# A change to a kernel

A Trainium2 kernel in raw Bass for eight cores. Each change is traced through the code before it is run; then its result is given, and at the end why.

## The inputs

The reference program's inputs, by name, type and shape, before any split over the cores:

~~~text
x: float32 [8, 128, 256]
ctx_2048: float32 [8, 128, 256]
mask_1xSxS2_ff0: float32 [1, 128, 128]
L0_xattn_Wq: float32 [256, 2048]
L0_xattn_bq: float32 [2048]
L0_xattn_Wk: float32 [256, 512]
L0_xattn_bk: float32 [512]
L0_xattn_Wv: float32 [256, 512]
L0_xattn_bv: float32 [512]
L0_xattn_Wo: float32 [2048, 256]
L0_xattn_qn_w: float32 [128]
L0_xattn_kn_w: float32 [128]
L0_ffn_gate_weight: float32 [32, 256]
L0_ffn_gate_up_proj: float32 [32, 192, 256]
L0_ffn_down_proj: float32 [32, 256, 96]
L1_xattn_wq: float32 [256, 256]
L1_xattn_bq: float32 [256]
L1_xattn_wkv: float32 [512, 256]
L1_xattn_bkv: float32 [512]
L1_xattn_wp: float32 [256, 256]
L1_xattn_bp: float32 [256]
L1_ffn_gate_w: float32 [1024, 256]
L1_ffn_gate_b: float32 [1024]
L1_ffn_val_w: float32 [1024, 256]
L1_ffn_val_b: float32 [1024]
L1_ffn_out_w: float32 [256, 1024]
L1_ffn_out_b: float32 [256]
~~~

## The kernel

This version passes the check below. Parts that the changes do not touch are left out, as marked.

~~~python
from contextlib import ExitStack
import concourse.bass as bass
from concourse import mybir
P = 128
BANK = 512
F32 = mybir.dt.float32
F32R = mybir.dt.float32r
BF16 = mybir.dt.bfloat16
ALU = mybir.AluOpType
ACT = mybir.ActivationFunctionType
AX_X = mybir.AxisListType.X
CORES = 8
B, S, D = 8, 128, 256
KC = D // P
NH0, NKV0, HD0 = 16, 4, 128
GH = NH0 // NKV0
NE, TOPK, INTER = 32, 8, 96
# ... lines 18 to 20 left out
GW = EG * INTER
GT = GW // P
NH1 = 16
HD1 = D // NH1
HC = P // HD1
HB = 4
VW = HD1 + 1
LAST1 = D - HB * HD1
HIDDEN = 4 * D
HALF = HIDDEN // 2
QUARTER = HIDDEN // 4
POOLS = 208
QUADRANT = 32
HP = QUADRANT // HD1
HT = HIDDEN // P
RND = 12582912.0
LN_EPS, RMS_EPS = 1e-5, 1e-6
WGU = 2 * KC * GW
WDN = GT * D
WM = WGU + WDN
LEAD = 4
# ... lines 42 to 48 stand in the diff
    (0, D), (D, D), (2 * D, HIDDEN), (2 * D + HIDDEN, HIDDEN), (2 * D + 2 * HIDDEN, D)))
ROWS = 3 * D + 2 * HIDDEN
K_MADE, K_SQ, K_SUMS, K_NORM, K_SCALED, K_TURNED, K_KEPT = range(1, 8)
SIGNALS = """
x_in ctx_in cols_in mask_in bk_in wk_in wv_in gate_in wkv1_in wqp_in bias1_in wf_in0 wf_in1 wf_in2 out_stored
ident ones bk_zeroed head_mask powers key_scale
# ... lines 55 to 59 left out
k1_made k1_kept v1_made v1_kept v1_ready pair_mask keys1
wqp_scale wqp_ready wqp_turned wqp_kept wp_split units_zeroed
wsum gamma_made gamma_ready wf_raw wf_clipped wf_ready
x3_scale x3_ready x3_turned x3_kept q1_made q1_kept0 q1_kept1 s1 s1_max s1_exp p1_turned p1_kept0 p1_kept1
pv1 o1_made o1_by_127 o_ready o_turned o1_kept out1 x2_biased x3_added
# ... lines 65 to 68 left out
def build(nc, io, out):
    with ExitStack() as ctx:
        room = ctx
        def sb(name, shape, dt=F32):
            return room.enter_context(nc.sbuf_tensor(name, shape, dt))
        psum = ctx.enter_context(nc.psum_tensor("psum", [P, 8 * BANK], F32))
        bank = [psum[:, i * BANK:(i + 1) * BANK] for i in range(8)]
# ... lines 76 to 81 left out
        cols = sb("cols", [P, COLS])
        mask = sb("mask", [P, S])
        gate_t = sb("gate_t", [P, KC, NE])
        wkv1 = sb("wkv1", [P, KC, 2 * D])
        wqp = sb("wqp", [P, 2 * KC, D])
# ... lines 87 to 89 left out
        ident = sb("ident", [P, P])
        ones = sb("ones", [P, P])
# ... lines 92 to 99 left out
        w_scale = sb("w_scale", [P, 2 * KC])
# ... lines 101 to 143 left out
        share = sb("share", [P, TOPK])
        cum = sb("cum", [P, TOPK])
        kept = sb("kept", [P, TOPK])
        left = sb("left", [P, TOPK])
# ... lines 148 to 154 stand in the diff
        amax = sb("amax", [P, 4])
        scale = sb("scale", [P, 4])
        inv = sb("inv", [P, 4])
        low = sb("low", [P, 4])
        whole = sb("whole", [P, D])
        centred = sb("centred", [P, D])
        nmax1 = sb("nmax1", [P, NH1])
        rinv1 = sb("rinv1", [P, NH1])
# ... lines 163 to 169 left out
        v1b = sb("v1b", [P, NH1, VW])
# ... lines 171 to 185 left out
        wdl = sb("wdl", [P, WDN], F32R)
        wgh = sb("wgh", [P, 2, WGU], F32R)
        wgl = sb("wgl", [P, 2, WGU], F32R)
        hh = sb("hh", [P, 2, GW], F32R)
# ... lines 190 to 197 stand in the diff
        wp_hi = sb("wp_hi", [P, KC, D], F32R)
        wp_lo = sb("wp_lo", [P, KC, D], F32R)
        o1_127 = sb("o1_127", [P, D])
        attention1.close()
        room = ctx
        units = sb("units", [P, 3 * QUADRANT])
        units_t = sb("units_t", [3 * QUADRANT, P], F32R)
        gate_b = sb("gate_b", [3 * QUADRANT, HIDDEN], F32R)
# ... lines 206 to 209 left out
        hid_rnd = sb("hid_rnd", [P, HIDDEN])
        hid_t = sb("hid_t", [P, HT, S], BF16)
        y = sb("y", [P, D])
        SA, SB, TURN, QA, QB, PT, OT, ACC = 0, 7, 2, 4, 5, 6, 3, 1
        q_bank = (bank[QA], bank[QB])
        s_bank = (bank[SA], bank[SB])
        gu_bank = ((bank[3], bank[4]), (bank[5], bank[6]), (bank[7], bank[0]))
        p1_bank = (bank[0], bank[3])
        q1_bank = (bank[3], bank[0])
        s1_bank = (bank[4], bank[5], bank[6], bank[7])
        H_BANK = (0, 4, 5, 3)
        turned_quarter = lambda i: by_head(bank[H_BANK[i]][:, 0:QUARTER], QUARTER // P)
        turned_place = lambda i: hid_t[:, i * HT // 4:(i + 1) * HT // 4, :]
        LATE = 6
        block = ctx.enter_context(nc.Block())
        def wait_kept(engine, g):
            if g in SPLIT_DOWN:
                engine.wait_ge(s["h_split"], SPLIT_DOWN.index(g) + 1)
            else:
                engine.wait_ge(s["h_kept"], WHOLE_DOWN.index(g) + 1)
        def turned_bank(g):
            return bank[0] if g >= LEAD and g % 2 == 0 else bank[TURN]
        def down_place(g):
            if g < LEAD:
                return wdh[:, :], wdl[:, :]
            i, half = divmod(g - LEAD, 2)
            at = slice(half * WDN, (half + 1) * WDN)
            return wgh[:, i, at], wgl[:, i, at]
        by_head = lambda a, n: a.rearrange("p (h e) -> p h e", h=n)
        spread = lambda a, n: a.rearrange("p (h o) -> p h o", o=1).broadcast_to([P, a.shape[1], n])
        heads = lambda g: slice(g * GH, (g + 1) * GH)
        @block.sync
        def _(sp):
            sp.dma_start(x[:, :], io["x"]).then_inc(s["x_in"], 16)
            sp.dma_start(wkv0[:, 0], io["wk0"]).then_inc(s["wk_in"], 16)
            for g in range(NKV0):
                sp.dma_start(wq[:, g], io["wq"][g]).then_inc(wq_in[g], 16)
                if g == 0:
                    sp.dma_start(cols[:, :], io["cols"]).then_inc(s["cols_in"], 16)
# ... lines 249 to 253 left out
            sp.dma_start(wkv1[:, :, :], io["wkv1"]).then_inc(s["wkv1_in"], 16)
            sp.dma_start(gate_t[:, :, :], io["gate_t"]).then_inc(s["gate_in"], 16)
            sp.dma_start(wqp[:, :, :], io["wqp"]).then_inc(s["wqp_in"], 16)
# ... lines 257 to 266 left out
        def _(pe):
            def turn(to, src, n, signal):
                for c in range(n):
                    last = nc.tensor.transpose(to[:, c * P:(c + 1) * P], src[:, c * P:(c + 1) * P], ident[:, :])
                last.then_inc(s[signal], 1)
            def keep_clock(n, to):
                for _ in range(n):
                    nc.tensor.matmul(to[:, 0:P], ones[:, :], ones[:, :], start=True, stop=True)
            pe.wait_ge(s["ones"], 1)
            keep_clock(WARM_START, bank[QA])
            pe.wait_ge(s["ident"], 2)
# ... lines 278 to 346 left out
            def keys1():
# ... lines 348 to 387 left out
            def weight_sizes(first, end):
                pe.wait_ge(s["wsum"], end)
                nc.tensor.matmul(bank[SB][:, first:end], ones[:, :], wsum[:, first:end], start=True, stop=True).then_inc(s["gamma_made"], 1)
# ... lines 391 to 410 left out
            def gate_up(g):
# ... lines 412 to 415 left out
                if g == 1:
                    pe.wait_ge(s["v1_kept"], 1)
                    pe.wait_ge(s["wqp_kept"], 2)
                if g == 2:
                    pe.wait_ge(s["gamma_ready"], 1)
                if g >= 3:
                    pe.wait_ge(s["weighed"], g - 2)
                if g >= LEAD:
                    pe.wait_ge(s["x_lo"], 1)
                    for half in range(2):
                        pe.wait_ge(s["wgu_lo"], 2 * (g - LEAD) + half + 1)
                        for c in range(KC):
                            at = slice((half * KC + c) * GW, (half * KC + c + 1) * GW)
                            high, low = wgh[:, g % 2, at], wgl[:, g % 2, at]
                            to = gu_bank[g % 3][half][:, 0:GW]
# ... lines 431 to 435 left out
                for half in range(2):
                    for c in range(KC):
                        at = (half * KC + c) * GW
                        last = nc.tensor.matmul(gu_bank[g % 3][half][:, 0:GW], xn_t[:, 1, c, :], wm[:, g, at:at + GW],
                                                start=c == 0, stop=c == KC - 1)
                last.then_inc(s["gate_up"], 1)
            def turn_hidden(g):
# ... lines 443 to 452 left out
                turn(turned_bank(g), h0[:, g % 3], GT, "h_turned")
            def down(g):
                wait_kept(pe, g)
                to = bank[ACC][:, 0:D]
                if g not in SPLIT_DOWN:
                    for t in range(GT):
                        at = WGU + t * D
                        last = nc.tensor.matmul(to, h0_t[:, g % 2, t * P:(t + 1) * P], wm[:, g, at:at + D],
                                                start=False, stop=g == NG - 1 and t == GT - 1)
                else:
                    pe.wait_ge(s["wdn_lo"], SPLIT_DOWN.index(g) + 1)
                    place = down_place(g)
                    for t in range(GT):
                        high, low = (w[:, t * D:(t + 1) * D] for w in place)
                        h_high, h_low = (h[:, g % 2, t * P:(t + 1) * P] for h in (hh, hl))
                        nc.tensor.matmul(to, h_high, high, start=False, stop=False)
                        nc.tensor.matmul(to, h_high, low, start=False, stop=False)
                        last = nc.tensor.matmul(to, h_low, high, start=False, stop=g == NG - 1 and t == GT - 1)
# ... lines 471 to 478 left out
                down(g)
            for g in range(NG - AHEAD, NG):
                if g + 1 < NG:
                    turn_hidden(g + 1)
# ... lines 483 to 508 stand in the diff
                    pe.wait_ge(s[f"p1_kept{j % 2}"], j // 2)
                for r in range(HB):
                    last = nc.tensor.transpose(p1_bank[j % 2][:, r * S:(r + 1) * S], prob1[:, j * HB + r, :], ident[:, :])
                last.then_inc(s["p1_turned"], 1)
            def attend1(j):
                pe.wait_ge(s[f"p1_kept{j % 2}"], j // 2 + 1)
                if j == 0:
                    pe.wait_ge(s["v1_ready"], 1)
                    pe.wait_ge(s["x2_biased"], 1)
                for r in range(HB):
                    h = j * HB + r
                    to = bank[ACC][:, h * VW:(h + 1) * VW] if j < 3 else bank[LATE][:, r * VW:(r + 1) * VW]
                    last = nc.tensor.matmul(to, p1_t[:, j, r * S:(r + 1) * S],
                                            v1b[:, h, :], start=True, stop=True)
                last.then_inc(s["pv1"], 1)
            for c in range(KC):
                scores1(c)
            keep_clock(WARM_MAXIMA, bank[TURN])
            turn_probs1(0)
            keep_clock(WARM_PROBS, bank[TURN])
            turn_probs1(1)
            attend1(0)
            turn_probs1(2)
# ... lines 532 to 538 stand in the diff
            turn(bank[TURN], whole, KC, "o_turned")
            pe.wait_ge(s["o1_kept"], 1)
            pe.wait_ge(s["wp_split"], 2)
            for part in (wp_hi, wp_lo):
                for c in range(KC):
                    last = nc.tensor.matmul(bank[0][:, 0:D], o1_t[:, c, :], part[:, c, :], start=part is wp_hi and c == 0,
                                            stop=part is wp_lo and c == KC - 1)
            last.then_inc(s["out1"], 1)
            keep_clock(WARM_NORM, bank[5])
            pe.wait_ge(s["x4_ready"], 1)
            turn(bank[TURN], whole, KC, "x4_turned")
            pe.wait_ge(s["x4_kept"], 1)
            pe.wait_ge(s["wf_ready"], 2)
            for half in range(2):
                at = slice(half * HALF, (half + 1) * HALF)
                for c in range(KC):
                    last = nc.tensor.matmul(s1_bank[2 + half], x4_t[:, c, :], w_ffn[:, 1, c * HIDDEN:][:, at],
                                            start=c == 0, stop=c == KC - 1)
                    if half == 0 and c == 0:
                        pe.wait_ge(s["x4_ready"], 2)
                        nc.tensor.transpose(bank[TURN][0:3 * QUADRANT, 0:P], units[:, :], ident[:, :]).then_inc(s["x4_turned"], 1)
                last.then_inc(s["mm_val"], 1)
                for c in range(KC):
                    nc.tensor.matmul(s1_bank[half], x4_t[:, c, :], w_ffn[:, 0, c * HIDDEN:][:, at], start=c == 0, stop=False)
# ... lines 563 to 565 left out
                nc.tensor.matmul(s1_bank[half], units_t[:, :], gate_b[:, at], start=False, stop=True).then_inc(s["mm_gate"], 1)
            keep_clock(WARM_HIDDEN, bank[TURN])
            for quarter, signal, n in ((0, "h_ready0", 1), (3, "h_ready1", 1), (1, "h_ready0", 2), (2, "h_ready0", 2)):
                pe.wait_ge(s[signal], n)
                turn(bank[H_BANK[quarter]], hid_rnd[:, quarter * QUARTER:(quarter + 1) * QUARTER], QUARTER // P, "hid_turned")
            pe.wait_ge(s["wf_ready"], 3)
            for i, (quarter, signal, n) in enumerate(((0, "hid_kept1", 1), (3, "hid_kept0", 1), (1, "hid_kept1", 2), (2, "hid_kept0", 2))):
                pe.wait_ge(s[signal], n)
                for r in range(HT // 4):
                    c = quarter * HT // 4 + r
                    last = nc.tensor.matmul(bank[ACC][:, 0:D], hid_t[:, c, :], w_ffn[:, 2, c * D:(c + 1) * D],
# ... lines 577 to 579 left out
        def _(dve):
            steps = [0]
            def chained(ins):
                steps[0] += 1
                ins.then_inc(s["chain"], 1)
                dve.wait_ge(s["chain"], steps[0])
            def moments(n, src):
# ... lines 587 to 589 left out
            def variance(n):
                i = n - 1
                nc.vector.tensor_scalar(vpe[:, i:i + 1], mv[:, i, 1:2], LN_EPS, None, ALU.add).then_inc(s[f"vpe{n}"], 1)
# ... lines 593 to 596 left out
            def normed_and_quantised(n, src, i, floor):
                a = amax[:, i:i + 1]
                moments(n, src)
                nc.vector.tensor_scalar(low[:, i:i + 1], mv[:, n - 1, 1:2], LN_EPS, floor ** 2, ALU.add, ALU.mult).then_inc(s[f"vpe{n}"], 1)
                ins = nc.vector.tensor_scalar(centred[:, :], src, mv[:, n - 1, 0:1], None, ALU.subtract)
                variance(n)
                chained(ins)
                chained(nc.vector.tensor_reduce(a, centred[:, :], AX_X, ALU.max, apply_absolute_value=True))
                dve.wait_ge(s[f"rstd{n}"], 1)
                chained(nc.vector.tensor_scalar(a, a, 1.0 / 127.0, low[:, i:i + 1], ALU.mult, ALU.max))
                inverse = nc.vector.reciprocal(inv[:, i:i + 1], a)
                if n == 3:
                    dve.wait_ge(s["rstd3"], 2)
                    nc.vector.tensor_scalar(scale[:, i:i + 1], a, rstd[:, n - 1:n], None, ALU.mult).then_inc(s["x3_scale"], 1)
                chained(inverse)
                return nc.vector.tensor_scalar(whole[:, :], centred[:, :], inv[:, i:i + 1], RND, ALU.mult, ALU.add)
            nc.vector.memset(ones[:, :], 1.0).then_inc(s["ones"], 1)
# ... lines 614 to 618 left out
            dve.wait_ge(s["cols_in"], 16)
# ... lines 620 to 622 left out
            nc.vector.tensor_reduce(pair_mask[:, :], head_mask[:, :].rearrange("p (i j) -> p j i", j=HP), AX_X, ALU.add
                                    ).then_inc(s["pair_mask"], 1)
            def key_sums():
                dve.wait_ge(s["keys0"], K_SQ)
                chained(nc.vector.tensor_reduce(k_sum[:, 0, :], by_head(k_sq[:, :], NKV0), AX_X, ALU.add))
                nc.vector.tensor_scalar(k_sum[:, 1, :], k_sum[:, 0, :], HD0 * RMS_EPS, None, ALU.add).then_inc(s["keys0"], 1)
            def scale_keys():
                dve.wait_ge(s["keys0"], K_NORM)
                nc.vector.tensor_tensor(by_head(k_scaled[:, :], NKV0), by_head(bank[SA], NKV0), spread(k_norm[:, :], HD0),
                                        ALU.mult).then_inc(s["keys0"], 1)
            def keep_queries(g):
                dve.wait_ge(s["q_made"], g + 1)
                nc.vector.tensor_tensor(by_head(q_t[:, g, :], GH), by_head(q_bank[g % 2], GH),
                                        spread(cols[:, g * GH:(g + 1) * GH], S), ALU.add).then_inc(s["q_kept"], 1)
            def query_sums(g):
                dve.wait_ge(s["ssq"], g + 1)
                nc.vector.tensor_scalar(q_eps[:, heads(g)], bank[TURN][:, D + g * GH:D + (g + 1) * GH], HD0 * RMS_EPS, None,
                                        ALU.add).then_inc(s["q_eps"], 1)
            def masked_scores(g):
# ... lines 642 to 647 left out
                for r in range(GH):
                    h = g * GH + r
                    last = nc.vector.scalar_tensor_tensor(sc[:, g % 2, r * S:(r + 1) * S], s_bank[g % 2][:, r * S:(r + 1) * S],
                                                          q_norm[:, h:h + 1], mask[:, :], ALU.mult, ALU.add)
                last.then_inc(s["scores_read"], 1)
            def largest_scores(g):
                dve.wait_ge(s["scores_read"], g + 1)
                nc.vector.tensor_reduce(nmax[:, heads(g)], by_head(sc[:, g % 2], GH), AX_X, ALU.max, negate=True
# ... lines 656 to 659 left out
            def scales_of_wqp():
                dve.wait_ge(s["wqp_in"], 16)
                for j in range(2):
                    last = nc.vector.tensor_reduce(w_amax[:, j * KC:(j + 1) * KC], wqp[:, j * KC:(j + 1) * KC, :], AX_X, ALU.max,
                                                   apply_absolute_value=True)
                chained(last)
                chained(nc.vector.tensor_scalar(w_scale[:, :], w_amax[:, :], 1.0 / 127.0, 1e-8, ALU.mult, ALU.max))
                nc.vector.reciprocal(w_inv[:, :], w_scale[:, :]).then_inc(s["wqp_scale"], 1)
            def dequantised_wqp():
                dve.wait_ge(s["wqp_scale"], 1)
# ... lines 670 to 676 stand in the diff
                dve.wait_ge(s["pv"], g + 1)
                if g >= 2:
                    dve.wait_ge(s["y0"], g - 1)
                nc.vector.tensor_scalar(o_t[:, g % 2], bank[OT], cols[:, BV0][:, g:g + 1], None, ALU.add).then_inc(s["o_kept"], 1)
# ... lines 681 to 708 left out
            nc.vector.tensor_tensor(x1[:, :], x[:, :], bank[ACC][:, 0:D], ALU.add).then_inc(s["x1_added"], 1)
# ... lines 710 to 712 left out
            nc.vector.tensor_scalar(xn[:, :], x1[:, :], mv[:, 1, 0:1], None, ALU.subtract).then_inc(s["xn2"], 1)
            nc.vector.tensor_scalar(vpe[:, 1:2], mv[:, 1, 1:2], LN_EPS, None, ALU.add).then_inc(s["vpe2"], 1)
            def gammas(n, at):
                dve.wait_ge(s["gamma_made"], n)
                chained(nc.vector.tensor_scalar(gamma[:, at], bank[SB][:, at], 1.0 / (D * HIDDEN), 1e-5, ALU.mult, ALU.max))
                nc.vector.reciprocal(ginv[:, at], gamma[:, at]).then_inc(s["gamma_ready"], 1)
            def low_x():
                dve.wait_ge(s["x_hi"], 1)
                nc.vector.tensor_tensor(xl[:, :, :], xn_t[:, 1], xh[:, :, :].bitcast(F32), ALU.subtract).then_inc(s["x_lo"], 1)
            gammas(1, slice(0, 2))
# ... lines 723 to 726 left out
            nc.vector.tensor_tensor(r_max[:, :], r_max[:, :], rstd[:, 1:2], ALU.mult).then_inc(s["r_max"], 1)
# ... lines 728 to 748 left out
            def weighed_gate_times_up(g):
# ... lines 750 to 752 left out
                for e in range(EG):
                    at = slice(e * INTER, (e + 1) * INTER)
# ... lines 755 to 757 left out
            def clipped_wf(j):
                dve.wait_ge(s["wf_raw"], j + 1)
                nc.vector.tensor_scalar(wf[:, j, :], wf[:, j, :], RND + 1.0, RND - 1.0, ALU.min, ALU.max).then_inc(s["wf_clipped"], 1)
            def ternary_wf(j):
                dve.wait_ge(s["wf_clipped"], j + 1)
                nc.vector.tensor_scalar(w_ffn[:, j, :], wf[:, j, :], RND, None, ALU.subtract).then_inc(s["wf_ready"], 1)
            def low_gate_up(g, half):
                dve.wait_ge(s["wgu_hi"], 2 * (g - LEAD) + half + 1)
                at = slice(half * WGU // 2, (half + 1) * WGU // 2)
                nc.vector.tensor_tensor(wgl[:, g % 2, at], wm[:, g, at], wgh[:, g % 2, at].bitcast(F32), ALU.subtract
                                        ).then_inc(s["wgu_lo"], 1)
            def low_down(g):
                dve.wait_ge(s["wdn_hi"], SPLIT_DOWN.index(g) + 1)
                high, low = down_place(g)
                nc.vector.tensor_tensor(low, wm[:, g, WGU:], high.bitcast(F32), ALU.subtract).then_inc(s["wdn_lo"], 1)
            def low_hidden(g):
                dve.wait_ge(s["h_hi"], SPLIT_DOWN.index(g) + 1)
                nc.vector.tensor_tensor(hl[:, g % 2, :], turned_bank(g)[:, 0:GW], hh[:, g % 2, :].bitcast(F32), ALU.subtract
# ... lines 776 to 802 left out
            weighed_gate_times_up(7)
            low_down(6)
            low_hidden(6)
            clipped_wf(1)
# ... lines 807 to 822 stand in the diff
            def weighted_values(h, n, sums):
                part = sums[:, 0:n * VW].rearrange("p (h d) -> p h d", h=n)
                chained(nc.vector.reciprocal(rinv1[:, h:h + n], part[:, :, HD1]))
                nc.vector.tensor_tensor(by_head(o1[:, h * HD1:(h + n) * HD1], n), part[:, :, 0:HD1], spread(rinv1[:, h:h + n], HD1),
                                        ALU.mult).then_inc(s["o1_made"], 1)
            largest1(0)
            largest1(1)
            largest1(2)
            keep_probs1(0)
            largest1(3)
            keep_probs1(1)
            ternary_wf(1)
            chained(nc.vector.memset(o1[:, D + 1:], 127.0 * 1e-8))
            keep_probs1(3)
            dve.wait_ge(s["pv1"], 3)
            weighted_values(0, NH1 - HB, bank[ACC])
            dve.wait_ge(s["o1_made"], 1)
            chained(nc.vector.tensor_reduce(o1[:, D:D + 1], o1[:, 0:LAST1], AX_X, ALU.max, apply_absolute_value=True))
            dve.wait_ge(s["pv1"], 4)
            weighted_values(NH1 - HB, HB, bank[LATE])
            dve.wait_ge(s["o1_made"], 2)
            chained(nc.vector.tensor_reduce(amax[:, 1:2], o1[:, LAST1:], AX_X, ALU.max, apply_absolute_value=True))
            chained(nc.vector.reciprocal(inv[:, 1:2], amax[:, 1:2]))
            dve.wait_ge(s["o1_by_127"], 2)
            nc.vector.tensor_scalar(whole[:, :], o1_127[:, :], inv[:, 1:2], RND, ALU.mult, ALU.add).then_inc(s["o_ready"], 1)
            scaled = nc.vector.tensor_scalar(scale[:, 1:2], amax[:, 1:2], 1.0 / 127.0, None, ALU.mult)
# ... lines 849 to 851 left out
            nc.vector.scalar_tensor_tensor(x3[:, :], bank[0][:, 0:D], scale[:, 1:2], x2b[:, :], ALU.mult, ALU.add
                                           ).then_inc(s["x3_added"], 1)
            dve.wait_ge(s["x3_added"], 1)
            normed_and_quantised(4, x3[:, :], 2, 1e-5 / 127.0).then_inc(s["x4_ready"], 1)
            dve.wait_ge(s["rstd4"], 2)
            for j in range(2):
                last = nc.vector.scalar_tensor_tensor(unit[:, j:j + 1], amax[:, 2:3], rstd[:, 3:4], gamma[:, j:j + 1], ALU.mult, ALU.mult)
# ... lines 859 to 862 left out
            for row in range(2):
                nc.vector.tensor_copy(units[:, row * QUADRANT:row * QUADRANT + 1], unit_hi[:, :].bitcast(F32))
            nc.vector.tensor_tensor(units[:, 2 * QUADRANT:2 * QUADRANT + 1], inv_unit[:, :], unit_hi[:, :].bitcast(F32), ALU.subtract
                                    ).then_inc(s["x4_ready"], 1)
            chained(nc.vector.memset(hid[:, HIDDEN + 1:], 1e-5))
            halves = [slice(half * HALF, (half + 1) * HALF) for half in range(2)]
            for half in range(2):
                dve.wait_ge(s["mm_val"], half + 1)
                nc.vector.scalar_tensor_tensor(val[:, halves[half]], bank[6 + half], unit[:, 1:2], bias1[:, BVAL][:, halves[half]],
                                               ALU.mult, ALU.add).then_inc(s["val_biased"], 1)
            def hidden(half):
                dve.wait_ge(s["gate_silu"], half + 1)
                dve.wait_ge(s["val_biased"], half + 1)
                at = slice(half * HALF + POOLS, (half + 1) * HALF)
                nc.vector.tensor_tensor(hid[:, at], gate_s[:, at], val[:, at], ALU.mult).then_inc(s["hid_dve"], 1)
            largest = lambda to, src: nc.vector.tensor_reduce(to, src, AX_X, ALU.max, apply_absolute_value=True)
# ... lines 879 to 881 left out
            first = largest(hid[:, HIDDEN:HIDDEN + 1], hid[:, 0:HALF])
            hidden(1)
            chained(first)
# ... lines 885 to 890 left out
            for at in (slice(0, QUARTER), slice(QUARTER, 3 * QUARTER)):
                nc.vector.tensor_scalar(hid_rnd[:, at], hid_127[:, at], inv[:, 3:4], RND, ALU.mult, ALU.add).then_inc(s["h_ready0"], 1)
            nc.vector.tensor_scalar(unit[:, 2:3], amax[:, 3:4], gamma[:, 2:3], 1.0 / 127.0, ALU.mult, ALU.mult)
            for i, quarter in ((1, 3), (3, 2)):
                dve.wait_ge(s["hid_turned"], i + 1)
                nc.vector.tensor_scalar(turned_place(quarter), turned_quarter(quarter), RND, None, ALU.subtract).then_inc(s["hid_kept0"], 1)
            dve.wait_ge(s["ffn_out"], 1)
            dve.wait_ge(s["x3_biased"], 1)
            nc.vector.scalar_tensor_tensor(y[:, :], bank[ACC][:, 0:D], unit[:, 2:3], x3b[:, :], ALU.mult, ALU.add).then_inc(s["done"], 1)
        @block.scalar
        def _(act):
# ... lines 902 to 904 left out
            act.wait_ge(s["ones"], 1)
            nc.scalar.activation(seen[:, 0:1], ones[:, 0:1], ACT.Exp)
            def keep_x(n):
                act.wait_ge(s[f"x{n}_turned"], 1)
                nc.scalar.activation(xn_t[:, n - 1], by_head(bank[TURN][:, 0:D], KC), ACT.Copy).then_inc(s[f"x{n}_kept"], 1)
            def keep_keys():
                act.wait_ge(s["keys0"], K_TURNED)
                act.wait_ge(s["key_scale"], 1)
                nc.scalar.activation(k_t[:, :], bank[PT], ACT.Copy, scale=key_scale[:, 0:1]).then_inc(s["keys0"], 1)
# ... lines 914 to 918 left out
            def exps(g):
# ... lines 920 to 922 left out
                for r in range(GH):
                    h = g * GH + r
                    last = nc.scalar.activation(prob[:, g % 2, r * S:(r + 1) * S], sc[:, g % 2, r * S:(r + 1) * S], ACT.Exp,
                                                bias=nmax[:, h:h + 1], accum_out=rsum[:, h:h + 1])
                last.then_inc(s["exps"], 1)
            def keep_probs(g):
# ... lines 929 to 931 left out
                nc.scalar.activation(p_t[:, g % 2], bank[PT], ACT.Copy).then_inc(s["p_kept"], 1)
            def keep_out(g):
# ... lines 934 to 936 left out
                nc.scalar.activation(o_t[:, g % 2], bank[OT], ACT.Identity, bias=cols[:, BV0][:, g:g + 1]).then_inc(s["o_kept"], 1)
            keep_x(1)
            act.wait_ge(s["keys0"], K_MADE)
            nc.scalar.activation(k_sq[:, :], bank[SA], ACT.Square).then_inc(s["keys0"], 1)
# ... lines 941 to 944 left out
            act.wait_ge(s["cols_in"], 16)
# ... lines 946 to 949 left out
            nc.scalar.activation(v[:, :], bank[ACC], ACT.Copy).then_inc(s["v_kept"], 1)
# ... lines 951 to 957 left out
            def sizes(j):
                act.wait_ge(s[f"wf_in{j}"], 16)
                act.wait_ge(s["q_made"], NKV0)
                if j == 2:
                    act.wait_ge(s["down"], 1)
                    own, src = wm[:, 0, 0:KC * HIDDEN], wf[:, j, :]
                else:
                    own, src = wq[:, j * KC:(j + 1) * KC], wf[:, j, :].rearrange("p (g c n) -> p g c n", g=KC, c=KC)
                nc.scalar.activation(own, src, ACT.Abs, accum_out=wsum[:, j:j + 1]).then_inc(s["wsum"], 1)
            act.wait_ge(s["k1_made"], 1)
            for c in range(KC):
                last = nc.scalar.activation(k1_t[:, c, :], bank[QA][:, c * S:(c + 1) * S], ACT.Identity, bias=cols[:, BK1][:, c:c + 1])
# ... lines 970 to 972 left out
            act.wait_ge(s["v1_made"], 1)
            nc.scalar.activation(v1[:, :], bank[QB][:, 0:D], ACT.Copy).then_inc(s["v1_kept"], 1)
            keep_x(2)
            act.wait_ge(s["x2_kept"], 1)
# ... lines 977 to 983 stand in the diff
            def silus(g):
                act.wait_ge(s["gate_up"], g + 1)
                if g >= 2:
                    act.wait_ge(s["weighed"], g - 1)
                nc.scalar.activation(silu[:, g % 2, :], gu_bank[g % 3][0][:, 0:GW], ACT.Silu, scale=rstd[:, 1:2]).then_inc(s["silu"], 1)
            def keep_hidden(g):
# ... lines 990 to 992 left out
                if g not in SPLIT_DOWN:
                    nc.scalar.activation(h0_t[:, g % 2, :], turned_bank(g)[:, 0:GW], ACT.Copy).then_inc(s["h_kept"], 1)
                else:
                    nc.scalar.activation(hh[:, g % 2, :], turned_bank(g)[:, 0:GW], ACT.Copy).then_inc(s["h_hi"], 1)
            def high_gate_up(g, half):
# ... lines 998 to 1000 left out
                at = slice(half * WGU // 2, (half + 1) * WGU // 2)
                nc.scalar.activation(wgh[:, g % 2, at], wm[:, g, at], ACT.Copy).then_inc(s["wgu_hi"], 1)
            def high_down(g):
# ... lines 1004 to 1008 left out
                nc.scalar.activation(down_place(g)[0], wm[:, g, WGU:], ACT.Copy).then_inc(s["wdn_hi"], 1)
            def raw_wf(j):
                act.wait_ge(s["gamma_ready"], 2 if j == 2 else 1)
                nc.scalar.activation(wf[:, j, :], wf[:, j, :], ACT.Copy, bias=RND, scale=ginv[:, j:j + 1]).then_inc(s["wf_raw"], 1)
# ... lines 1013 to 1038 left out
            silus(7)
            keep_hidden(5)
            high_down(6)
            keep_hidden(6)
            sizes(2)
# ... lines 1044 to 1060 stand in the diff
            act.wait_ge(s["p1_turned"], 3)
            nc.scalar.activation(p1_t[:, 2, :], p1_bank[0], ACT.Copy).then_inc(s["p1_kept0"], 1)
            act.wait_ge(s["bias1_in"], 16)
            nc.scalar.activation(gate_b[:, :], bias1[0:3 * QUADRANT, BG], ACT.Copy).then_inc(s["gate_b_split"], 1)
            for n, at in ((1, slice(0, LAST1)), (2, slice(LAST1, D))):
                act.wait_ge(s["o1_made"], n)
                nc.scalar.activation(o1_127[:, at], o1[:, at], ACT.Copy, scale=127.0).then_inc(s["o1_by_127"], 1)
            act.wait_ge(s["o_turned"], 1)
            nc.scalar.activation(o1_t[:, :, :], by_head(bank[TURN][:, 0:D], KC), ACT.Copy, bias=-RND).then_inc(s["o1_kept"], 1)
            nc.scalar.activation(seen[:, 1:2], ident[:, 0:1], ACT.Silu)
            act.wait_ge(s["wf_clipped"], 3)
            nc.scalar.activation(w_ffn[:, 2, :], wf[:, 2, :], ACT.Copy, bias=-RND).then_inc(s["wf_ready"], 1)
            act.wait_ge(s["x4_turned"], 1)
            nc.scalar.activation(x4_t[:, :, :], by_head(bank[TURN][:, 0:D], KC), ACT.Copy, bias=-RND).then_inc(s["x4_kept"], 1)
            act.wait_ge(s["x4_turned"], 2)
            nc.scalar.activation(units_t[:, :], bank[TURN][0:3 * QUADRANT, 0:P], ACT.Copy).then_inc(s["x4_kept"], 1)
            for half in range(2):
                act.wait_ge(s["mm_gate"], half + 1)
                nc.scalar.activation(gate_s[:, half * HALF:(half + 1) * HALF], s1_bank[half], ACT.Silu, scale=unit[:, 0:1]
                                     ).then_inc(s["gate_silu"], 1)
            for half in range(2):
                at = slice(half * HALF, (half + 1) * HALF)
                act.wait_ge(s["hid_dve"], half + 1)
                act.wait_ge(s["hid_pool"], half + 1)
                nc.scalar.activation(hid_127[:, at], hid[:, at], ACT.Copy, scale=127.0).then_inc(s["hid_by_127"], 1)
            act.wait_ge(s["h_inv"], 1)
            act.wait_ge(s["hid_by_127"], 2)
            nc.scalar.activation(hid_rnd[:, 3 * QUARTER:], hid_127[:, 3 * QUARTER:], ACT.Copy, bias=RND, scale=inv[:, 3:4]
                                 ).then_inc(s["h_ready1"], 1)
            for i, quarter in ((0, 0), (2, 1)):
                act.wait_ge(s["hid_turned"], i + 1)
                nc.scalar.activation(turned_place(quarter), turned_quarter(quarter), ACT.Copy, bias=-RND).then_inc(s["hid_kept1"], 1)
        @block.gpsimd
        def _(pool):
            nc.gpsimd.memset(ident[:, :], 0.0).then_inc(s["ident"], 1)
            nc.gpsimd.memset(pos_half[:, :], 0.5).then_inc(s["powers"], 1)
            nc.gpsimd.memset(neg_half[:, :], -0.5).then_inc(s["powers"], 1)
            pool.wait_ge(s["ident"], 1)
            nc.gpsimd.affine_select(out=ident[:, :], in_=ident[:, :], compare_op=ALU.not_equal, fill=1.0,
                                    base=0, pattern=[[-1, P]], channel_multiplier=1).then_inc(s["ident"], 1)
# ... lines 1101 to 1106 left out
            nc.gpsimd.memset(head_mask[:, :], float(HD1) ** -0.5).then_inc(s["head_mask"], 1)
            pool.wait_ge(s["head_mask"], 1)
            nc.gpsimd.affine_select(out=head_mask[:, :], in_=head_mask[:, :], compare_op=ALU.is_ge, fill=0.0,
                                    base=0, pattern=[[-HD1, HC]], channel_multiplier=1).then_inc(s["head_mask"], 1)
            pool.wait_ge(s["head_mask"], 2)
            nc.gpsimd.affine_select(out=head_mask[:, :], in_=head_mask[:, :], compare_op=ALU.is_ge, fill=0.0,
                                    base=HD1 - 1, pattern=[[HD1, HC]], channel_multiplier=-1).then_inc(s["head_mask"], 1)
# ... lines 1114 to 1116 left out
            def normed_probs(g):
# ... lines 1118 to 1120 left out
                nc.gpsimd.tensor_tensor(by_head(probn[:, g % 2], GH), by_head(prob[:, g % 2], GH), spread(rinv[:, heads(g)], S),
                                        ALU.mult).then_inc(s["probs"], 1)
# ... lines 1123 to 1127 left out
            normed_probs(0)
            query_norms(3)
            normed_probs(1)
            normed_probs(2)
            normed_probs(3)
# ... lines 1133 to 1138 stand in the diff
                spread_keys(c)
            inverse_std(2)
            pool.wait_ge(s["gate_up"], 1)
            nc.gpsimd.memset(v1b[:, :, HD1:VW], 1.0)
            pool.wait_ge(s["weighed"], NG)
# ... lines 1144 to 1146 left out
            nc.gpsimd.tensor_tensor(v1b[:, :, 0:HD1], by_head(v1[:, :], NH1), by_head(bias1[:, BV1], NH1), ALU.add).then_inc(s["v1_ready"], 1)
            def floor_and_inverse_std(n, i):
                pool.wait_ge(s[f"vpe{n}"], 1)
                nc.gpsimd.tensor_tensor(low[:, i:i + 1], low[:, i:i + 1], pos_half[:, :], ALU.pow).then_inc(s[f"rstd{n}"], 1)
                inverse_std(n, 2)
# ... lines 1152 to 1158 stand in the diff
            nc.gpsimd.tensor_tensor(low_row, bias1[QUADRANT:QUADRANT + 1, BG], low_row.bitcast(F32), ALU.subtract
                                    ).then_inc(s["gate_b_split"], 1)
            pool.wait_ge(s["gate_b_split"], 2)
            floor_and_inverse_std(4, 2)
            pool.wait_ge(s["x4_ready"], 2)
            nc.gpsimd.tensor_tensor(x3b[:, :], x3[:, :], bias1[:, BO], ALU.add).then_inc(s["x3_biased"], 1)
            for half in range(2):
                pool.wait_ge(s["gate_silu"], half + 1)
                pool.wait_ge(s["val_biased"], half + 1)
                at = slice(half * HALF, half * HALF + POOLS)
                nc.gpsimd.tensor_tensor(hid[:, at], gate_s[:, at], val[:, at], ALU.mult).then_inc(s["hid_pool"], 1)
def lay_out(i):
    import numpy as np
    a = {n: np.asarray(w) for n, w in i.items()}
# ... lines 1173 to 1185 stand in the diff
    shared = {
# ... lines 1187 to 1194 stand in the diff
    }
    shared = {f"in_{n}": np.ascontiguousarray(w) for n, w in shared.items()}
    return [{**shared, "in_x": np.ascontiguousarray(a["x"][b]), "in_ctx_t": np.ascontiguousarray(chunked(a["ctx_2048"][b].T))}
            for b in range(CORES)]
def kernel(**inputs):
    import numpy as np
# ... lines 1201 to 1208 left out
    return np.stack([r.results[b]["out"] for b in range(CORES)])
~~~

## The check

Each version is built for the chip and then run in the instruction-level simulator with its race detector on. The run must end, and the outputs must be finite and agree with the reference within bounds. A version can fail by a data race, a semaphore race, a deadlock, NaN or inf, wrong values, a read of memory that it has not written, or a refusal by the build. The simulator fills memory that was never written with NaN and refuses most reads of bytes that still belong to an earlier tile.

## Change 1, to the kernel above

~~~diff
--- before.py
+++ after.py
@@ -42,7 +42,7 @@
 AHEAD = 3
 SPLIT_DOWN = (1, 3, 4, 5, 6)
 WHOLE_DOWN = tuple(g for g in range(NG) if g not in SPLIT_DOWN)
-WARM_START, WARM_KEYS, WARM_QUERY, WARM_MAXIMA, WARM_NORM, WARM_PROBS, WARM_LAST, WARM_OUT, WARM_HIDDEN = 11, 1, 12, 6, 15, 2, 1, 6, 15
+WARM_START, WARM_KEYS, WARM_QUERY, WARM_MAXIMA, WARM_NORM, WARM_PROBS, WARM_OUT, WARM_HIDDEN = 11, 1, 6, 6, 15, 2, 6, 15
 BQ0, BV0, QN, KN, BQ1, BK1 = (slice(a, a + n) for a, n in ((0, NH0), (16, NKV0), (20, 1), (21, 1), (22, KC), (24, KC)))
 COLS = 26
 BV1, BP, BG, BVAL, BO = (slice(a, a + n) for a, n in (
@@ -148,7 +148,9 @@
         find = sb("find", [P, TOPK])
         comb = sb("comb", [P, NE])
         kd = sb("kd", [P, KC, HP, S])
-        wqp_t = sb("wqp_t", [P, 2, KC, D])
+        wq_whole = sb("wq_whole", [P, KC, D], BF16)
+        wp_t = sb("wp_t", [P, KC, D])
+        q1_bias = sb("q1_bias", [P, KC, S])
         gamma = sb("gamma", [P, 3])
         ginv = sb("ginv", [P, 3])
         w_ffn = sb("w_ffn", [P, 3, KC * HIDDEN], BF16)
@@ -190,8 +192,9 @@
         hl = sb("hl", [P, 2, GW], F32R)
         split.close()
         room = attention1
-        x_dq = sb("x_dq", [P, D])
-        x3_t = sb("x3_t", [P, KC, S])
+        diag = sb("diag", [P, S])
+        token_scale = sb("token_scale", [P, S])
+        x3_t = sb("x3_t", [P, KC, S], BF16)
         q1_t = sb("q1_t", [P, KC, S])
         prob1 = sb("prob1", [P, NH1, S])
         p1_t = sb("p1_t", [P, 4, HB * S])
@@ -483,26 +486,30 @@
                 down(g)
                 if g == NG - 2:
                     weight_sizes(2, 3)
-            keep_clock(WARM_QUERY, bank[5])
+            quadrant = lambda j: slice(j * QUADRANT, (j + 1) * QUADRANT)
+            place = lambda j, c: s1_bank[j][:, c * HP * S:(c + 1) * HP * S]
+            pe.wait_ge(s["keys1"], KC)
+            pe.wait_ge(s["gamma_ready"], 2)
+            for c in range(KC):
+                for j in range(4):
+                    nc.tensor.matmul(place(j, c), q1_bias[quadrant(j), c, :], kd[quadrant(j), c, :, :], start=c == 0, stop=False)
+            keep_clock(WARM_QUERY, bank[TURN])
             pe.wait_ge(s["x3_ready"], 1)
-            turn(bank[TURN], x_dq, KC, "x3_turned")
+            turn(bank[TURN], whole, KC, "x3_turned")
             pe.wait_ge(s["x3_kept"], 1)
+            nc.tensor.matmul(bank[0][:, S:2 * S], ones[:, :], diag[:, :], start=True, stop=True).then_inc(s["x3_turned"], 1)
+            pe.wait_ge(s["x3_kept"], 2)
             pe.wait_ge(s["wqp_kept"], 2)
             for j in range(KC):
                 for c in range(KC):
-                    last = nc.tensor.matmul(q1_bank[j][:, 0:S], wqp_t[:, 0, c, j * P:(j + 1) * P], x3_t[:, c, :],
+                    last = nc.tensor.matmul(q1_bank[j][:, 0:S], wq_whole[:, c, j * P:(j + 1) * P], x3_t[:, c, :],
                                             start=c == 0, stop=c == KC - 1)
                 last.then_inc(s["q1_made"], 1)
             def scores1(c):
                 pe.wait_ge(s[f"q1_kept{c}"], 1)
-                pe.wait_ge(s["keys1"], c + 1)
-                pe.wait_ge(s["gamma_ready"], 2)
                 for j in range(4):
-                    rows = slice(j * QUADRANT, (j + 1) * QUADRANT)
-                    last = nc.tensor.matmul(s1_bank[j][:, c * HP * S:(c + 1) * HP * S], q1_t[rows, c, :], kd[rows, c, :, :],
-                                            start=True, stop=True)
-                    if c == KC - 1:
-                        last.then_inc(s["s1"], 1)
+                    last = nc.tensor.matmul(place(j, c), q1_t[quadrant(j), c, :], kd[quadrant(j), c, :, :], start=False, stop=c == KC - 1)
+                last.then_inc(s["s1"], 1)
             def turn_probs1(j):
                 pe.wait_ge(s["s1_exp"], j + 1)
                 if j >= 2:
@@ -532,7 +539,6 @@
             attend1(1)
             turn_probs1(3)
             attend1(2)
-            keep_clock(WARM_LAST, bank[TURN])
             attend1(3)
             keep_clock(WARM_OUT, bank[5])
             pe.wait_ge(s["o_ready"], 1)
@@ -670,7 +676,9 @@
                 for r in range(2 * KC):
                     last = nc.vector.tensor_scalar(wqp[:, r, :], wqp[:, r, :], w_inv[:, r:r + 1], RND, ALU.mult, ALU.add)
                 chained(last)
-                for r in range(2 * KC):
+                for r in range(KC):
+                    nc.vector.tensor_scalar(wqp[:, r, :], wqp[:, r, :], RND, None, ALU.subtract)
+                for r in range(KC, 2 * KC):
                     last = nc.vector.tensor_scalar(wqp[:, r, :], wqp[:, r, :], RND, w_scale[:, r:r + 1], ALU.subtract, ALU.mult)
                 last.then_inc(s["wqp_ready"], 1)
             def keep_out(g):
@@ -807,16 +815,20 @@
             gammas(2, slice(2, 3))
             dve.wait_ge(s["down"], NG)
             x2 = bank[ACC][:, 0:D]
-            chained(normed_and_quantised(3, x2, 0, 1e-8))
-            dve.wait_ge(s["x3_scale"], 1)
-            nc.vector.tensor_scalar(x_dq[:, :], whole[:, :], RND, scale[:, 0:1], ALU.subtract, ALU.mult).then_inc(s["x3_ready"], 1)
+            normed_and_quantised(3, x2, 0, 1e-8).then_inc(s["x3_ready"], 1)
             nc.vector.tensor_tensor(x2b[:, :], x2, bias1[:, BP], ALU.add).then_inc(s["x2_biased"], 1)
-            dve.wait_ge(s["q1_made"], 2)
-            nc.vector.tensor_scalar(q1_t[:, 1, :], q1_bank[1][:, 0:S], cols[:, BQ1][:, 1:2], None, ALU.add).then_inc(s["q1_kept1"], 1)
-            def largest1(j):
-                dve.wait_ge(s["s1"], j + 1)
-                nc.vector.tensor_reduce(nmax1[:, j * HB:(j + 1) * HB], by_head(s1_bank[j], HB), AX_X, ALU.max, negate=True
-                                        ).then_inc(s["s1_max"], 1)
+            dve.wait_ge(s["x3_turned"], 2)
+            chained(nc.vector.tensor_copy(token_scale[:, :], bank[0][:, S:2 * S]))
+            for c in range(KC):
+                dve.wait_ge(s["q1_made"], c + 1)
+                nc.vector.scalar_tensor_tensor(q1_t[:, c, :], q1_bank[c][:, 0:S], w_scale[:, c:c + 1], token_scale[:, :],
+                                               ALU.mult, ALU.mult).then_inc(s[f"q1_kept{c}"], 1)
+            def largest1(n):
+                c, pair = divmod(n, 2)
+                dve.wait_ge(s["s1"], c + 1)
+                four = psum[:, 4 * BANK:8 * BANK].rearrange("p (j c i k) -> p j c i k", j=4, c=KC, i=HP)[:, 2 * pair:2 * pair + 2, c]
+                nc.vector.tensor_reduce(nmax1[:, n * HB:(n + 1) * HB].rearrange("p (j i) -> p j i", j=2), four, AX_X, ALU.max,
+                                        negate=True).then_inc(s["s1_max"], 1)
             def keep_probs1(j):
                 dve.wait_ge(s["p1_turned"], j + 1)
                 nc.vector.tensor_copy(p1_t[:, j, :], p1_bank[j % 2]).then_inc(s[f"p1_kept{j % 2}"], 1)
@@ -977,7 +989,7 @@
             nc.scalar.activation(xh[:, :, :], xn_t[:, 1], ACT.Copy).then_inc(s["x_hi"], 1)
             for j in range(2):
                 act.wait_ge(s["wqp_turned"], j + 1)
-                nc.scalar.activation(wqp_t[:, j], by_head(bank[(SA, PT)[j]], KC), ACT.Copy).then_inc(s["wqp_kept"], 1)
+                nc.scalar.activation((wq_whole, wp_t)[j][:, :, :], by_head(bank[(SA, PT)[j]], KC), ACT.Copy).then_inc(s["wqp_kept"], 1)
             act.wait_ge(s["r_max"], 1)
             nc.scalar.activation(r_ex[:, :], bank[TURN][:, D:D + NE], ACT.Exp, bias=r_max[:, 0:1], scale=rstd[:, 1:2], accum_out=r_sum[:, 0:1]
                                  ).then_inc(s["ex"], 1)
@@ -1044,17 +1056,19 @@
             keep_hidden(7)
             nc.scalar.activation(seen[:, 0:1], ident[:, 0:1], ACT.Exp)
             act.wait_ge(s["down"], NG)
-            nc.scalar.activation(wp_hi[:, :, :], wqp_t[:, 1], ACT.Copy).then_inc(s["wp_split"], 1)
+            nc.scalar.activation(wp_hi[:, :, :], wp_t[:, :, :], ACT.Copy).then_inc(s["wp_split"], 1)
             raw_wf(2)
+            act.wait_ge(s["x3_scale"], 1)
+            nc.scalar.activation(diag[:, :], ident[:, :], ACT.Copy, scale=scale[:, 0:1]).then_inc(s["x3_kept"], 1)
             act.wait_ge(s["x3_turned"], 1)
-            nc.scalar.activation(x3_t[:, :, :], by_head(bank[TURN][:, 0:D], KC), ACT.Copy).then_inc(s["x3_kept"], 1)
-            act.wait_ge(s["q1_made"], 1)
-            nc.scalar.activation(q1_t[:, 0, :], q1_bank[0][:, 0:S], ACT.Identity, bias=cols[:, BQ1][:, 0:1]).then_inc(s["q1_kept0"], 1)
-            def exps1(j):
-                act.wait_ge(s["s1_max"], j + 1)
+            nc.scalar.activation(x3_t[:, :, :], by_head(bank[TURN][:, 0:D], KC), ACT.Copy, bias=-RND).then_inc(s["x3_kept"], 1)
+            def exps1(n):
+                act.wait_ge(s["s1_max"], n + 1)
+                c, pair = divmod(n, 2)
                 for r in range(HB):
-                    h = j * HB + r
-                    last = nc.scalar.activation(prob1[:, h, :], s1_bank[j][:, r * S:(r + 1) * S], ACT.Exp, bias=nmax1[:, h:h + 1])
+                    h = n * HB + r
+                    at = (c * HP + r % HP) * S
+                    last = nc.scalar.activation(prob1[:, h, :], s1_bank[2 * pair + r // HP][:, at:at + S], ACT.Exp, bias=nmax1[:, h:h + 1])
                 last.then_inc(s["s1_exp"], 1)
             for j in range(4):
                 exps1(j)
@@ -1133,6 +1147,8 @@
             def spread_keys(c):
                 keys = k1_t[:, c, :].rearrange("p (o e) -> p o e", o=1).broadcast_to([P, HP, S])
                 nc.gpsimd.tensor_tensor(kd[:, c], keys, spread(pair_mask[:, :], S), ALU.mult).then_inc(s["keys1"], 1)
+            pool.wait_ge(s["cols_in"], 16)
+            nc.gpsimd.tensor_copy(q1_bias[:, :, :], spread(cols[:, BQ1], S))
             pool.wait_ge(s["pair_mask"], 1)
             pool.wait_ge(s["k1_kept"], 1)
             for c in range(KC):
@@ -1152,7 +1168,7 @@
             floor_and_inverse_std(3, 0)
             pool.wait_ge(s["x3_ready"], 1)
             pool.wait_ge(s["wp_split"], 1)
-            nc.gpsimd.tensor_tensor(wp_lo[:, :, :], wqp_t[:, 1], wp_hi[:, :, :].bitcast(F32), ALU.subtract).then_inc(s["wp_split"], 1)
+            nc.gpsimd.tensor_tensor(wp_lo[:, :, :], wp_t[:, :, :], wp_hi[:, :, :].bitcast(F32), ALU.subtract).then_inc(s["wp_split"], 1)
             pool.wait_ge(s["wp_split"], 2)
             pool.wait_ge(s["gate_b_split"], 1)
             low_row = gate_b[QUADRANT:QUADRANT + 1, :]
@@ -1173,13 +1189,10 @@
     def chunked(w):
         return w.reshape(-1, P, w.shape[1]).transpose(1, 0, 2)
     wq = chunked(a["L0_xattn_Wq"]).reshape(P, KC, NKV0, GH * HD0).transpose(2, 0, 1, 3)
-    c, p = np.divmod(np.arange(D), P)
-    own = (HB * (p // QUADRANT) + HP * c + p % QUADRANT // HD1) * HD1 + p % HD1
-    wkv1 = np.concatenate([a["L1_xattn_wkv"][:D][own], a["L1_xattn_wkv"][D:]])
     cols = np.concatenate([
         a["L0_xattn_bq"].reshape(NH0, HD0).T, a["L0_xattn_bv"].reshape(NKV0, HD0).T,
         a["L0_xattn_qn_w"][:, None], a["L0_xattn_kn_w"][:, None],
-        a["L1_xattn_bq"][own].reshape(KC, P).T, a["L1_xattn_bkv"][:D][own].reshape(KC, P).T], axis=1)
+        a["L1_xattn_bq"].reshape(KC, P).T, a["L1_xattn_bkv"][:D].reshape(KC, P).T], axis=1)
     gu = a["L0_ffn_gate_up_proj"]
     inner = [w.reshape(NG, GW, KC, P).transpose(0, 3, 2, 1).reshape(NG, P, KC * GW) for w in (gu[:, :INTER], gu[:, INTER:])]
     down = a["L0_ffn_down_proj"].transpose(0, 2, 1).reshape(NG, GT, P, D).transpose(0, 2, 1, 3).reshape(NG, P, GT * D)
@@ -1187,8 +1200,8 @@
         "wk0": chunked(a["L0_xattn_Wk"]), "wv0": chunked(a["L0_xattn_Wv"]), "wq": wq, "wo": chunked(a["L0_xattn_Wo"]),
         "bk": a["L0_xattn_bk"][None], "cols": cols, "mask": a["mask_1xSxS2_ff0"][0],
         "gate_t": chunked(a["L0_ffn_gate_weight"].T), "wm": np.concatenate([*inner, down], axis=2),
-        "wkv1": chunked(wkv1.T),
-        "wqp": np.concatenate([w.reshape(KC, P, D) for w in (a["L1_xattn_wq"][own], a["L1_xattn_wp"])]).transpose(1, 0, 2),
+        "wkv1": chunked(a["L1_xattn_wkv"].T),
+        "wqp": np.concatenate([w.reshape(KC, P, D) for w in (a["L1_xattn_wq"], a["L1_xattn_wp"])]).transpose(1, 0, 2),
         "gate_w": chunked(a["L1_ffn_gate_w"].T).reshape(P, -1), "val_w": chunked(a["L1_ffn_val_w"].T).reshape(P, -1),
         "out_w": chunked(a["L1_ffn_out_w"].T).reshape(P, -1),
         "bias1": np.concatenate([a["L1_xattn_bkv"][D:], a["L1_xattn_bp"], a["L1_ffn_gate_b"], a["L1_ffn_val_b"], a["L1_ffn_out_b"]]),
~~~

### Trace

**Step 1. The hunks in order.**
- Constants: `WARM_LAST` goes, `WARM_QUERY` becomes 6.
- Buffers: `wqp_t` becomes `wq_whole` (BF16) and `wp_t`; `q1_bias` is new.
- attention1 buffers: `x_dq` becomes `diag` and `token_scale`; `x3_t` becomes BF16.
- PE: bias matmuls into banks 4 to 7; `whole` is turned; `ones` by `diag` goes into bank 0 columns S:2S; q1 uses whole numbers; `scores1` accumulates and increments `s1` once per c.
- PE: the `WARM_LAST` keep_clock goes.
- DVE: rows r < KC of `wqp` stay unscaled; `x3_ready` moves; `token_scale`, both `q1_t` writes and `largest1` by c and pair.
- ACT: turned weights to two buffers; `diag`; `x3_t` with -RND; `exps1` reads two banks for each n.
- Pool: `q1_bias`; `wp_lo` from `wp_t`.
- Host: the permutation `own` goes.

**Step 2. Space and names.** `wqp_t` took 4096 B per partition; `wq_whole` 1024, `wp_t` 2048 and `q1_bias` 1024 add to 4096. In attention1, 512+512+512 replaces 1024+1024. There is no growth. `WARM_LAST` had one printed use, which is removed.

**Step 3. Is the weight arithmetic the same?** `wqp[p, r, :]` is output feature r*128+p. q1 block c has output features on its partitions, so `w_scale[:, c:c+1]` is the right factor. Integers up to 127 are exact in BF16. The second rounding loop follows `chained(last)`, and its own last instruction carries `wqp_ready`. The values agree.

**Step 4. Token scale.** `diag` has scale[p] on its diagonal, and `ones.T @ diag` gives scale[s] in column s on every partition. `scale[:, 0:1]` is signalled by `x3_scale`, for which ACT waits. `x3_kept` reaches 1 by `diag` and 2 by `x3_t`, both on ACT in that order. PE waits for 1 before reading `diag` and for 2 before reading `x3_t`. No cycle: ACT needs `x3_turned` 1, which the turn of `whole` gives before PE waits for `x3_kept`.

**Step 5. Bias.** `spread(cols[:, BQ1], S)` is [128, 2, 128], the shape of `q1_bias`. The Pool copy carries no increment. Does `keys1` cover it? Each Q7 core takes its instructions in FIFO order, and a later instruction completes only when all eight are done, so `keys1` at 2 covers the copy. PE waits for `keys1` KC.

**Step 6. Accumulation flags.** For c = 0, start=True clears the bits of each of banks 4 to 7 on all quadrants, since M is 128. For c = 1, start=False finds clear bits at columns 256:512 and overwrites them. `scores1(0)` and `scores1(1)` then add. `keep_clock` between them writes bank 2 only. Different row tiles go to different banks. The sums are right.

**Step 7. Earlier users of banks 4 to 7.** `gate_up(7)` used banks 5 and 6, `gate_up(6)` banks 3 and 4. `down(7)` waits for its kept hidden values, made from the weighed product, though the first lines of `turn_hidden` are left out. Bank 7 column 2 holds the weight size; `gammas(2, ...)` reads it before `gamma_ready` 2, and PE waits for that. This closes.

**Step 8. Head order.** Natural feature c*128 + j*32 + i*16 is head 8c + 2j + i. `exps1(n)` with n = 2c + pair and r = 2(j - 2*pair) + i gives 4n + r = 8c + 2j + i. First, n = 0, r = 3: bank 4+1, column (0+1)*128, head 3. Middle, n = 2, r = 0: c = 1, bank 4, column 256, head 8. Last, n = 3, r = 3: bank 7, column 384, head 15. `nmax1` is filled in the same (j, i) order. Dropping `own` from all the q and k arrays fits this.

**Step 9. Bank 0 during q1.** PE: `matmul(bank[0][:, S:2 * S], ...)` increments `x3_turned` to 2. DVE waits for 2 and runs `tensor_copy(token_scale, bank[0][:, S:2 * S])`. What holds PE's j = 1 matmuls, which write `q1_bank[1][:, 0:S]`, also bank 0? PE waits only for `x3_kept` 2 and `wqp_kept` 2, both given by ACT and neither downstream of the DVE copy. So a PE write and a DVE read of bank 0 on all quadrants are unordered. The bytes are disjoint and start=True leaves the data alone, so the values would survive. The Trainium skill's PSUM page says, however, that disjoint columns of one bank × quadrant still collide and raise an error.

**Step 10. Banks 4 to 7 during scores.** DVE: q1_t[:, 0] gives `q1_kept0`, then q1_t[:, 1] gives `q1_kept1`, then `largest1(0)` waits for `s1` >= 1. PE: `scores1(0)` writes columns 0:256 of banks 4 to 7 and increments `s1` to 1; `scores1(1)` needs only `q1_kept1`, given before `largest1(0)` begins. So DVE reads banks 4 and 5, columns 0:256, while PE may write columns 256:512 of the same banks. Is there a wait from `s1_max` back to PE? None is printed between the two calls: `for c in range(KC): scores1(c)`. `q1_kept1` costs one short DVE instruction, whereas `scores1(0)` is four fp32 matmuls of 256 columns, so PE most likely goes straight on and the accesses overlap in time. The earlier code raised `s1` only at `c == KC - 1`, when each bank was complete.

**Step 11. ACT against DVE.** `exps1(0)` starts at `s1_max` 1 and reads banks 4 and 5 at c = 0. DVE goes on to `largest1(1)` (banks 6 and 7) and then `largest1(2)`, reading banks 4 and 5 at c = 1. Nothing orders `largest1(2)` after `exps1(0)`. `exps1(0)` can also overlap `scores1(1)`. The PSUM page names read against read as a collision too. The former `largest1(j)` and `exps1(j)` had one bank for each j.

**Step 12. The rest.** `turn_probs1(0)` writes bank 0 after `s1_exp` 1, so after both q1 reads. `whole` is rewritten for `o_ready` only after `pv1`, behind the turn. `wp_lo` waits for `wp_split` 1 and reads `wp_t`, covered by PE's and ACT's earlier waits. `scalar_tensor_tensor` has one PSUM tensor input, which is legal. The attention1 buffers allocated after `split.close()` are first written after `down` NG.

**Step 13. Weighing.** Values, space, waits and coverage hold. What remains includes unordered access by two engines to one PSUM bank: bank 0 between the `token_scale` copy and q1 for j = 1, then banks 4 to 7 between the c = 0 maxima and `scores1(1)`, then ACT against DVE and against PE's `scores1(1)`. The missing order in the first two is certain from the printed waits. The first met is bank 0. No bytes overlap, so a detector that looked only at bytes would let it through; the check is expected to count bank conflicts. The forecast is a data race by PSUM bank conflict.

Verdict before the run: it fails with a data race (chance of passing: 36 in 100).

### Result

The version failed with a data race.

~~~text
PsumBankConflict: PSUM bank conflict (core 0): PE WRITE(psum) and the earlier DVE READ(psum) both use PSUM bank 0, partitions 0-31, and nothing orders them: the earlier instruction is DVE instruction #156 and engine PE is only synchronized with DVE instructions through #154.
Prior Instruction I-950 : DVE TensorCopy wait:S[x3_turned]>=2 out=[dt.float32@token_scale_set:[[128, 128], [1, 128]]] in=[dt.float32@psum_set+128:[[4096, 128], [1, 128]]]  update:S[chain]++1
Current Instruction I-522 :  PE Matmult out=[dt.float32@psum_set:[[4096, 128], [1, 128]]] in=[dt.bfloat16@x3_t_set:[[256, 128], [1, 128]], dt.bfloat16@wq_whole_set+128:[[512, 128], [1, 128]]] start_tensor_calc=True stop_tensor_calc=False tile_size=(128, 128) tile_position=(0, 0) 
~~~

## Trying a fix

Step 9 found this fault: DVE's earlier I-950 is the `token_scale` copy, PE's current I-522 the j = 1, c = 0 q1 matmul on bank 0. Steps 10 and 11 name the same slip on banks 4 to 7. PE must await the copy, and readers must await complete scores and alternate.

~~~diff
--- before.py
+++ after.py
@@ -502,4 +502,6 @@
             pe.wait_ge(s["wqp_kept"], 2)
             for j in range(KC):
+                if j == 1:
+                    pe.wait_ge(s["x3_turned"], 3)
                 for c in range(KC):
                     last = nc.tensor.matmul(q1_bank[j][:, 0:S], wq_whole[:, c, j * P:(j + 1) * P], x3_t[:, c, :],
@@ -819,5 +821,6 @@
             nc.vector.tensor_tensor(x2b[:, :], x2, bias1[:, BP], ALU.add).then_inc(s["x2_biased"], 1)
             dve.wait_ge(s["x3_turned"], 2)
-            chained(nc.vector.tensor_copy(token_scale[:, :], bank[0][:, S:2 * S]))
+            nc.vector.tensor_copy(token_scale[:, :], bank[0][:, S:2 * S]).then_inc(s["x3_turned"], 1)
+            dve.wait_ge(s["x3_turned"], 3)
             for c in range(KC):
                 dve.wait_ge(s["q1_made"], c + 1)
@@ -826,5 +829,7 @@
             def largest1(n):
                 c, pair = divmod(n, 2)
-                dve.wait_ge(s["s1"], c + 1)
+                dve.wait_ge(s["s1"], KC)
+                if c == 1:
+                    dve.wait_ge(s["s1_exp"], pair + 1)
                 four = psum[:, 4 * BANK:8 * BANK].rearrange("p (j c i k) -> p j c i k", j=4, c=KC, i=HP)[:, 2 * pair:2 * pair + 2, c]
                 nc.vector.tensor_reduce(nmax1[:, n * HB:(n + 1) * HB].rearrange("p (j i) -> p j i", j=2), four, AX_X, ALU.max,
~~~

The third `x3_turned` increment follows the copy, so PE writes bank 0 only afterwards. `s1` at KC ends all score writes before any read; `s1_exp` 1 and 2 hold `largest1(2)` and `largest1(3)` behind `exps1(0)` and `exps1(1)`. No wait closes a cycle: those exponentials need only `s1_max` 1 and 2. A left-out use of `x3_turned`, or the c = 0 groups read without a stop flag, could still fail; both seem less likely than a pass. Chance of passing: 83 in 100.

The patched version passed the check.

The run confirms that ordering q1 for j = 1 behind the copy clears the message and that the new waits form no deadlock; the patched version was not run on a chip. The patch cures the fault. It gives up overlap of the copy with q1 for j = 1, of the c = 0 maxima with `scores1(1)`, and of the c = 1 maxima with the c = 0 exponentials on the same banks. No run tested the `s1` and `s1_exp` waits alone, and they rest on steps 10 and 11.

## Why change 1 failed

By the Trainium skill's page "PSUM — Partial Sum Buffer", two engines must be kept apart by bank and 32-partition quadrant, not by address. Before the change the scale was multiplied in on DVE before the turn, so bank 0 held no product to be read until `q1_made` 2, when PE had finished there.

On a chip. A chip would be harmed too if the two overlap in time. The PSUM page measured that TensorE writing and VectorE reading at disjoint columns of one bank × quadrant raises `PSUM_COLLISION`, and that colliding reads mostly return wrong data.

The trace in hindsight. The forecast was right, and step 9 decided it: it found the pair and the two ACT waits that fail to order it. The doubt in step 13, whether the detector looks only at bytes, is settled: it reports a bank conflict at disjoint columns. The first run stopped at bank 0, so no run showed the overlaps of steps 10 and 11. The patched version orders them as well, so its pass does not show whether the detector would have reported them. Step 7 leaned on left-out lines of `turn_hidden`.

To carry over. When a change parks a small product in free columns of a PSUM bank, list every access to that bank, in the same 32-partition quadrants, at whatever columns, and find the wait that orders the new write, and the new read, against each one by another engine.
